# A change to a kernel

A Trainium2 kernel in raw Bass. Each change is traced through the code before it is run; then its result is given, and at the end why.

## The inputs

From the reference program:

~~~python
kernel_name = 'mk_decoder_preln_d2_seqx_r8_54b733'
~~~

The reference program's inputs, by name, type and shape:

~~~text
x: float32 [64, 64, 128]
ctx_1024: float32 [64, 64, 128]
mask_1x1xSxS2_bk0: bool [1, 1, 64, 64]
L0_attn_w_dw: float32 [128, 3]
L0_attn_w_pw: float32 [128, 128]
L0_attn_w_qkv: float32 [384, 128]
L0_attn_w_o: float32 [128, 128]
L0_attn_w_gate: float32 [128, 128]
L0_attn_b_gate: float32 [128]
L0_attn_ln_g: float32 [128]
L0_attn_ln_b: float32 [128]
L0_attn_w_moe_gate: float32 [4, 128]
L0_attn_w1: float32 [4, 512, 128]
L0_attn_b1: float32 [4, 512]
L0_attn_w2: float32 [4, 128, 512]
L0_attn_b2: float32 [4, 128]
L0_xattn_g1: float32 [128]
L0_xattn_b1: float32 [128]
L0_xattn_g2: float32 [128]
L0_xattn_b2: float32 [128]
L0_xattn_Wq: float32 [128, 1024]
L0_xattn_Wkv: float32 [128, 2048]
L0_xattn_Wout: float32 [1024, 128]
L0_ffn_router_w: float32 [8, 128]
L0_ffn_rg: float32 [8, 128, 512]
L0_ffn_ru: float32 [8, 128, 512]
L0_ffn_rd: float32 [8, 512, 128]
L0_ffn_sg: float32 [128, 1024]
L0_ffn_su: float32 [128, 1024]
L0_ffn_sd: float32 [1024, 128]
L1_attn_Wq: float32 [128, 128]
L1_attn_bq: float32 [128]
L1_attn_Wk: float32 [128, 128]
L1_attn_bk: float32 [128]
L1_attn_Wv: float32 [128, 128]
L1_attn_bv: float32 [128]
L1_attn_Wo: float32 [128, 128]
L1_attn_bo: float32 [128]
L1_xattn_Wq: float32 [128, 1024]
L1_xattn_Wk: float32 [128, 1024]
L1_xattn_Wv: float32 [128, 1024]
L1_xattn_Wo: float32 [1024, 128]
L1_xattn_rel_bias: float32 [16, 32]
L1_ffn_router_w: float32 [8, 128]
L1_ffn_router_b: float32 [8]
L1_ffn_expert_w: float32 [8, 128, 128]
L1_ffn_expert_b: float32 [8, 128]
~~~

## The kernel

This version passes the check below. Parts that the changes do not touch are left out, as marked.

~~~python
from contextlib import ExitStack
import concourse.bass as bass
from concourse import mybir
import numpy as np
F32 = mybir.dt.float32
U32 = mybir.dt.uint32
U8 = mybir.dt.uint8
ALU = mybir.AluOpType
ACT = mybir.ActivationFunctionType
AX = mybir.AxisListType
P = 128
D = 128
SEQ = 64
NSEQ = 64
TOKENS = NSEQ * SEQ
TILES = TOKENS // P
# ... lines 17 to 21 left out
HP = H // 2
# ... lines 23 to 45 left out
def over(ap, axis, count):
    shape = list(ap.shape)
    return ap.unsqueeze(axis).broadcast_to(shape[:axis] + [count] + shape[axis:])
# ... lines 49 to 57 left out
        self.stats = sem(name + "_stats")
        self.var = sem(name + "_var")
        self.rstd = sem(name + "_rstd")
        self.normed = sem(name + "_normed")
def step_of(g, d):
    return g, d
def count(step, per, extra):
    g, d = step
    return per * g + (per * d + extra)
# ... lines 67 to 79 left out
def is_first(step):
    return isinstance(step[0], int) and step[1] == 0
def later(step, n):
    return step_of(step[0], step[1] + n)
def norm_stats(dve, m, step, src, sem, count_of_norms, before, tiles=2):
    total = tiles * count_of_norms
# ... lines 86 to 93 left out
def norm_root(pool, m, step, sem, count_of_norms, before, tiles=2):
    pool.wait_ge(sem.var, count(step, count_of_norms, before + 1))
    pool.tensor_tensor(m.rstd[:, 0:tiles], m.var_eps[:, 0:tiles], m.minus_half[:, 0:tiles], ALU.pow).then_inc(sem.rstd, 1)
def norm_apply(dve, m, step, src, dst, sem, count_of_norms, before, tiles=2):
# ... lines 98 to 104 left out
    l.NORMS = 3
# ... lines 106 to 114 left out
    l.ln = NormSemaphores(sem, "ln")
# ... lines 116 to 149 left out
def linear_attention(nc, m, latent):
# ... lines 151 to 159 left out
    with ExitStack() as ctx:
# ... lines 161 to 187 left out
        top = sb("top", [P, GT])
# ... lines 189 to 197 left out
        ln = NormSemaphores(sem, "ln")
# ... lines 199 to 212 left out
        exp_ready = sem("exp_ready")
# ... lines 214 to 218 left out
        inverse_ready = sem("inverse_ready")
# ... lines 220 to 665 left out
def latent_attention(nc, m, latent):
# ... lines 667 to 670 left out
    KEYS = 2 * SEQ
    UNITS = 8
    UP = HP // 2
    PROJ = HP
    NORMS = 3
    LEAD = 2
    LAG = 2
    with ExitStack() as ctx:
# ... lines 679 to 688 left out
        probs = sb("probs", [P, 4, UP, KEYS])
        probsT = sb("probsT", [P, 2, UP * P])
        top = sb("top", [P, 4, UP])
        total = sb("total", [P, 4, UP])
# ... lines 693 to 695 left out
        ln, kv_turned, kvT_ready = latent.ln, latent.kv_turned, latent.kvT_ready
# ... lines 697 to 702 left out
        top_ready = sem("top_ready")
        less_top = sem("less_top")
        exp_ready = sem("exp_ready")
        sum_ready = sem("sum_ready")
        inverse_ready = sem("inverse_ready")
# ... lines 708 to 719 left out
        def exists(step):
            return not isinstance(step[0], int) or step[0] + step[1] >= 0
# ... lines 722 to 724 left out
        with nc.Block() as block:
            @block.tensor
            def _(pe):
                def turn_inputs(step):
                    pe.wait_ge(ln.normed, count(step, 2 * NORMS, 2 * NORMS))
                    reach(pe, kv_ready, count(step, 1, 0))
                    for n, src in enumerate((cn, lat)):
                        for t in range(2):
                            mm = pe.transpose(bank(IN_BANK)[:, NS * n + P * t:NS * n + P * t + P], src[:, t, :],
                                              w["ident"][:])
                    mm.then_inc(kv_turned, 1)
# ... lines 736 to 740 left out
                def projection(step, k, n):
                    if n == 0:
                        pe.wait_ge(kvT_ready, count(step, 2, 2))
                    reach(pe, q_ready, count(step, PROJ, n - 1))
                    for a in range(2):
                        mm = pe.matmul(bank(PROJ_BANK + n % 2)[:, NS * a:NS * a + NS], qk_fold[:, 2 * n + a, :],
                                       kvT[:, k, :, SEQ:], start=True, stop=True)
                    mm.then_inc(proj_done, 1)
# ... lines 749 to 777 left out
                def turn_share(share):
                    pe.wait_ge(lns.normed, count(share, 2, 2))
# ... lines 780 to 782 left out
                def body(step, k, ahead):
                    share = later(step, -LAG)
                    for s in range(UNITS if ahead >= 0 else 4):
                        here, before = ahead >= 0, not is_first(step)
# ... lines 787 to 813 left out
            def _(act):
# ... lines 815 to 817 left out
                def copy(step, k, n):
                    act.wait_ge(proj_done, count(step, PROJ, n + 1))
                    act.activation(qT[:, k, :, 2 * n:2 * n + 2, :].rearrange("p s a q -> p a s q"),
                                   bank(PROJ_BANK + n % 2).rearrange("p (a s q) -> p a s q", a=2, q=SEQ), ACT.Copy)\
                        .then_inc(q_ready, 1)
# ... lines 823 to 826 left out
                def body(step, k, ahead):
                    share = later(step, -LAG)
                    for s in range(UNITS if ahead >= 0 else 4):
                        here, before = ahead >= 0, not is_first(step)
# ... lines 831 to 837 left out
                        if here:
                            act.wait_ge(less_top, count(step, UNITS, s + 1))
                            act.activation(probs[:, s % 4], probs[:, s % 4], ACT.Exp, scale=DHX ** -0.5)\
                                .then_inc(exp_ready, 1)
# ... lines 842 to 861 left out
            def _(pool):
# ... lines 863 to 869 left out
                def body(step, k, ahead):
                    for s in range(UNITS if ahead >= 0 else 1):
                        if s >= 1 or not is_first(step):
                            u = s - 1
                            pool.wait_ge(inverse_ready, count(step, UNITS, u + 1))
# ... lines 875 to 888 left out
            def _(dve):
# ... lines 890 to 903 left out
                def body(step, k, ahead):
                    for s in range(UNITS if ahead >= 0 else 5):
                        here, before = ahead >= 0, not is_first(step)
                        if here and s >= 1 or before and s < 1:
                            u = s - 1
                            dve.wait_ge(exp_ready, count(step, UNITS, u + 1))
                            dve.tensor_reduce(total[:, u % 4], probs[:, u % 4], AX.X, ALU.add).then_inc(sum_ready, 1)
                            dve.wait_ge(sum_ready, count(step, UNITS, u + 1))
                            dve.reciprocal(total[:, u % 4], total[:, u % 4]).then_inc(inverse_ready, 1)
                        if here:
                            scores = bank(s % 2).rearrange("p (h k) -> p h k", k=KEYS)
                            dve.wait_ge(scores_done, count(step, UNITS, s + 1))
                            dve.tensor_reduce(top[:, s % 4], scores, AX.X, ALU.max).then_inc(top_ready, 1)
                            reach(dve, probs_turned, count(step, UNITS, s - 3))
                            dve.wait_ge(top_ready, count(step, UNITS, s + 1))
                            dve.tensor_tensor(probs[:, s % 4], scores, over(top[:, s % 4], 2, KEYS), ALU.subtract)\
                                .then_inc(less_top, 1)
# ... lines 921 to 944 left out
def route_and_share(nc, m):
    w = m.w
    T = TILES
    UNITS = FS * GROUPS
# ... lines 949 to 951 left out
    with ExitStack() as ctx:
# ... lines 953 to 961 left out
        top = sb("top", [P, T])
        ranked = sb("ranked", [P, 2, T])
        pair_sum = sb("pair_sum", [P, T])
        first = sb("first", [P, T])
# ... lines 966 to 968 left out
        summed = sb("summed", [P, E1, T])
# ... lines 970 to 982 left out
        ln = NormSemaphores(sem, "ln")
# ... lines 984 to 992 left out
        exp_ready = sem("exp_ready")
# ... lines 994 to 1002 left out
        with nc.Block() as block:
# ... lines 1004 to 1012 left out
            def _(pe):
                pe.wait_ge(m.loaded_shared, 32)
                def turn_last():
                    pe.wait_ge(ln.normed, LAST)
# ... lines 1017 to 1075 left out
            def _(act):
                for n in range(UNITS):
# ... lines 1078 to 1087 left out
                    if n == 6:
                        act.wait_ge(routed, BELOW)
                        act.activation(prob[:], prob[:], ACT.Exp).then_inc(exp_ready, 1)
# ... lines 1091 to 1107 left out
            def _(dve):
# ... lines 1109 to 1116 left out
                def scale_logits(part):
# ... lines 1118 to 1125 left out
                    if part == 2:
                        dve.wait_ge(logits_done, 1)
                        dve.wait_ge(rms_ready, 1)
                        dve.tensor_tensor(prob[:], bank(ROUTE_BANK)[:, 0:E1 * T].rearrange("p (t e) -> p e t", e=E1),
                                          over(inverse_rms[:], 1, E1), ALU.mult).then_inc(routed, 1)
                def softmax(part):
                    if part == 0:
                        done(4)
                        dve.tensor_reduce(top[:], prob[:].rearrange(by_expert), AX.X, ALU.max).then_inc(routed, 1)
                        done(5)
                        dve.tensor_tensor(prob[:], prob[:], over(top[:], 1, E1), ALU.subtract).then_inc(routed, 1)
                    if part == 1:
                        dve.wait_ge(exp_ready, 1)
                        dve.tensor_reduce(top[:], prob[:].rearrange(by_expert), AX.X, ALU.add).then_inc(routed, 1)
                        done(7)
                        dve.reciprocal(top[:], top[:]).then_inc(routed, 1)
                    if part == 2:
                        done(8)
                        dve.tensor_tensor(prob[:], prob[:], over(top[:], 1, E1), ALU.mult).then_inc(routed, 1)
                def pick(part, j, values, made):
                    if part == 0:
                        done(made)
                        dve.tensor_reduce(ranked[:, j, :], values[:].rearrange(by_expert), AX.X, ALU.max).then_inc(routed, 1)
                    if part == 1:
                        done(made + 1)
                        dve.tensor_tensor(equal[:], values[:], over(ranked[:, j, :], 1, E1), ALU.is_equal).then_inc(routed, 1)
                        done(made + 2)
                        dve.tensor_tensor(equal[:], equal[:], over(w["left_ids"][:], 2, T), ALU.mult).then_inc(routed, 1)
                    if part == 2:
                        done(made + 3)
                        dve.tensor_reduce(first[:], equal[:].rearrange(by_expert), AX.X, ALU.max).then_inc(routed, 1)
                        done(made + 4)
                        dve.tensor_tensor(chosen[:, j], equal[:], over(first[:], 1, E1), ALU.is_equal).then_inc(routed, 1)
# ... lines 1159 to 1162 left out
                def weigh(part):
# ... lines 1164 to 1167 left out
                    if part == 1:
                        done(22)
                        dve.reciprocal(pair_sum[:], pair_sum[:]).then_inc(routed, 1)
                        done(23)
                        dve.tensor_tensor(m.pair_weights[:], ranked[:], over(pair_sum[:], 1, 2), ALU.mult).then_inc(routed, 1)
                def place(part):
                    if part == 0:
# ... lines 1175 to 1178 left out
                        dve.tensor_tensor(summed[:], summed[:], counts, ALU.subtract).then_inc(routed, 1)
                    if part == 1:
                        done(26)
                        dve.tensor_tensor(summed[:], summed[:], within, ALU.add).then_inc(routed, 1)
                        done(27)
                        dve.tensor_scalar(beyond[:], summed[:], float(CAP), float(4 * SLOTS), ALU.is_ge, ALU.mult).then_inc(routed, 1)
                    if part == 2:
                        dve.tensor_tensor(slot[:], summed[:], over(w["expert_base"][:], 2, T), ALU.add).then_inc(routed, 1)
                        done(29)
                        dve.tensor_tensor(slot[:], slot[:], beyond[:], ALU.add).then_inc(routed, 1)
                    if part == 3:
                        done(30)
                        dve.tensor_tensor(pair_slot[:], chosen[:], over(slot[:], 1, 2), ALU.mult).then_inc(routed, 1)
# ... lines 1192 to 1256 left out
    UNITS = 2 * FR
# ... lines 1258 to 1380 left out
    b.ln = NormSemaphores(sem, "ln")
# ... lines 1382 to 1389 left out
def causal_attention(nc, m, biased):
# ... lines 1391 to 1394 left out
    UNITS = 2
# ... lines 1396 to 1403 left out
    with ExitStack() as ctx:
# ... lines 1405 to 1418 left out
        probs = sb("probs", [P, 2, 2 * HP, SEQ])
        probsT = sb("probsT", [P, 2, 2, J, P])
        top = sb("top", [P, 2, 2 * HP])
# ... lines 1422 to 1428 left out
        ln = NormSemaphores(sem, "ln")
# ... lines 1430 to 1447 left out
        top_ready = sem("top_ready")
        less_top = sem("less_top")
        exp_ready = sem("exp_ready")
# ... lines 1451 to 1453 left out
        inverse_ready = sem("inverse_ready")
# ... lines 1455 to 1477 left out
        with nc.Block() as block:
            @block.sync
            def _(sp):
# ... lines 1481 to 1485 left out
                for par in range(2):
                    sp.dma_start(m.skewed[par].rearrange("h (r e) -> h r e", e=OFFSETS),
                                 over(by_offset[:, OFFSETS * par:OFFSETS * par + OFFSETS], 1, SEQ)).then_inc(offsets_stored, 16)
# ... lines 1489 to 1495 left out
            def _(pe):
# ... lines 1497 to 1520 left out
                def next_rows():
                    pe.wait_ge(biased.ln.normed, NEXT_NORMS)
# ... lines 1523 to 1525 left out
                def next_queries(n):
                    if n == 0:
                        pe.wait_ge(biased.in_ready, 1)
                    if n == 1:
                        pe.wait_ge(less_top, UNITS * STEPS)
# ... lines 1531 to 1533 left out
                def next_inputs():
                    pe.wait_ge(biased.ln.normed, 2 * NEXT_NORMS)
# ... lines 1536 to 1541 left out
                def turn_rows(step, k):
                    pe.wait_ge(ln.normed, count(step, 2, 2))
# ... lines 1544 to 1579 left out
                def turn(step, u, b):
                    if b == 0:
                        pe.wait_ge(exp_ready, count(step, UNITS, u + 1))
                    reach(pe, probsT_ready, count(step, 2 * UNITS, 2 * u + b))
                    for j in range(J):
                        at = 2 * QP * j + QP * b
                        mm = pe.transpose(bank(TURN_BANK)[:, P * j:P * j + P],
                                          probs[:, u, at:at + QP, :].rearrange("p a k -> p (a k)"), w["ident"][:])
# ... lines 1588 to 1615 left out
                def body(step, k, ahead):
                    here, before = ahead >= 0, has(step, 1)
                    if not before or ahead == 0:
                        score_inputs(step, 0)
                    if here:
# ... lines 1621 to 1627 left out
                    if not here:
# ... lines 1629 to 1638 left out
                    if not here:
                        next_queries(2)
                    if here:
# ... lines 1642 to 1650 left out
                    if here:
# ... lines 1652 to 1658 left out
                    if not here:
# ... lines 1660 to 1679 left out
            def _(act):
# ... lines 1681 to 1708 left out
                def exp(step, u):
                    act.wait_ge(less_top, count(step, UNITS, u + 1))
                    act.activation(probs[:, u], probs[:, u], ACT.Exp, scale=float(DH0) ** -0.5).then_inc(exp_ready, 1)
# ... lines 1712 to 1717 left out
                def body(step, k, ahead):
                    here, before = ahead >= 0, has(step, 1)
# ... lines 1720 to 1725 left out
                    if here:
                        exp(step, 0)
# ... lines 1728 to 1736 left out
                    if here:
# ... lines 1738 to 1740 left out
                        exp(step, 1)
                    if ahead == 0:
                        copy_next_q(0)
                    if not here:
# ... lines 1745 to 1753 left out
                act.activation(tiles_of(out_bias[0:1, :]), over(bank(1)[0:1, 0:D], 1, 2), ACT.Copy).then_inc(out_bias_ready, 1)
# ... lines 1755 to 1765 left out
            def _(pool):
# ... lines 1767 to 1775 left out
                def weigh(step):
                    rows = got[:, step % 2].rearrange("p (j t) d -> p j t d", j=2)
                    pool.wait_ge(gathered[step % 2], 16 * PAIRS * (step // 2 + 1))
                    pool.tensor_tensor(rows, rows, over(m.pair_weights[:, :, 2 * step:2 * step + 2], 3, D), ALU.mult)\
# ... lines 1780 to 1784 left out
                def add_pairs(step):
                    out = m.X[:, 2 * step:2 * step + 2, :]
# ... lines 1787 to 1792 left out
                def root(step):
                    norm_root(pool, m, step_of(0, step), ln, 1, 0)
# ... lines 1795 to 1823 left out
                for first in range(2):
                    norm_root(pool, m, step_of(0, first), biased.ln, 1, 0, NEXT_NORMS)
            @block.vector
            def _(dve):
                def row(step):
                    return lambda t: m.X[:, bass.ds(count(step, 2, t), 1), :]
                def next_tile(first):
                    return lambda t: m.X[:, 2 * first + t % 2, :]
                def next_stats(first):
                    norm_stats(dve, m, step_of(0, first), next_tile(first), biased.ln, 1, 0, NEXT_NORMS)
                def next_normed(first):
                    reach(dve, biased.in_turned, first)
                    norm_apply(dve, m, step_of(0, first), next_tile(first), lambda t: biased.xn[:, t, :], biased.ln, 1, 0, NEXT_NORMS)
# ... lines 1837 to 1839 left out
                def scale_mask():
# ... lines 1841 to 1843 left out
                    dve.tensor_scalar(hidden[:], mask[:], 1.0, -LOWEST, ALU.subtract, ALU.mult).then_inc(bias_step, 1)
                    dve.tensor_scalar(biased.scaled_mask[:], mask[:], DHX ** -0.5, None, ALU.mult).then_inc(bias_step, 1)
                def mask_bias():
                    dve.wait_ge(bias_loaded, 32)
                    dve.tensor_tensor(biased.bias[:], m.bias_values[:].rearrange("p (h k) -> p h k", h=HP), over(mask[:], 1, HP),
                                      ALU.mult).then_inc(bias_step, 1)
                    dve.wait_ge(bias_step, 4)
                    dve.tensor_tensor(biased.bias[:], biased.bias[:], over(hidden[:], 1, HP), ALU.add).then_inc(biased.bias_ready, 1)
                def stats(step):
                    dve.wait_ge(combined, count(step, ADDS, ADDS))
                    norm_stats(dve, m, step, row(step), ln, 1, 0)
                def normed(step):
                    reach(dve, hT_turned, count(step, 1, 0))
                    norm_apply(dve, m, step, row(step), lambda t: xn[:, t, :], ln, 1, 0)
                def softmax(step, u):
# ... lines 1859 to 1862 left out
                    dve.tensor_reduce(top[:, u].rearrange("p (g n) -> p g n", g=QUARTERS), scores, AX.X, ALU.max).then_inc(top_ready, 1)
                    reach(dve, probs_turned, count(step, 2 * UNITS, 2 * u - 2))
                    dve.wait_ge(top_ready, count(step, UNITS, u + 1))
                    dve.tensor_tensor(by_quarter(probs[:, u]), scores, by_quarter(over(top[:, u], 2, SEQ)), ALU.subtract)\
                        .then_inc(less_top, 1)
                def normalise(step, k):
                    dve.wait_ge(attn_done, count(step, UNITS, UNITS))
                    dve.reciprocal(rden[:], bank(ATTN_BANK)[:, NS:]).then_inc(inverse_ready, 1)
                    dve.wait_ge(inverse_ready, count(step, 1, 1))
                    dve.tensor_tensor(attnT[:], bank(ATTN_BANK)[:, 0:NS], rden[:], ALU.mult).then_inc(attn_ready, 1)
                def add(step):
                    dve.wait_ge(out_done, count(step, 1, 1))
                    out = m.X[:, bass.ds(count(step, 2, 0), 2), :]
                    dve.tensor_tensor(out, bank(ROW_BANK)[:, 0:NS].rearrange("p (t n) -> p t n", n=P), out, ALU.add)\
                        .then_inc(x_added, 1)
                def body(step, k, ahead):
                    here, before = ahead >= 0, has(step, 1)
                    if not here:
                        copy_next_q(1)
                    if here:
                        softmax(step, 0)
                    if ahead >= 2:
                        stats(later(step, 2))
# ... lines 1886 to 1889 left out
                    if here:
                        softmax(step, 1)
                    if ahead >= 2:
                        normed(later(step, 2))
                    if ahead in (0, 1):
                        next_stats(1 - ahead)
                    if not here:
# ... lines 1897 to 1903 left out
                    if not here:
# ... lines 1905 to 1911 left out
                for first in range(2):
                    stats(step_of(0, first))
                    normed(step_of(0, first))
                run_steps(dve, STEPS, body, DEPTH, LEAD)
                dve.wait_ge(x_added, STEPS)
def biased_attention(nc, m, b):
# ... lines 1918 to 1920 left out
    UNITS = 4
    UH = HP // 2
    PROJ = 12
    COPIES = PROJ // 2
    PER_SLOT = PROJ // UNITS
    NORMS = 4
    LEAD = 3
    LAG = 2
    with ExitStack() as ctx:
# ... lines 1930 to 1939 left out
        probs = sb("probs", [P, 4, UH, 2, SEQ])
        probsT = sb("probsT", [P, 2, UH, P])
        top = sb("top", [P, 4, 2 * UH])
        total = sb("total", [P, 4, 2 * UH])
# ... lines 1944 to 1946 left out
        ln, bias_ready, in_turned, in_ready = b.ln, b.bias_ready, b.in_turned, b.in_ready
# ... lines 1948 to 1951 left out
        biased = sem("biased")
        top_ready = sem("top_ready")
        less_top = sem("less_top")
        exp_ready = sem("exp_ready")
        sum_ready = sem("sum_ready")
        inverse_ready = sem("inverse_ready")
# ... lines 1958 to 1977 left out
            return v[k][:, (n - 8) // 2, N * (n % 2):N * (n % 2 + 1)]
        def proj_bank(n):
            return bank(b.proj_banks[n % 2])
        def exists(step):
# ... lines 1982 to 1987 stand in the diff
                pe.wait_ge(m.loaded_biased, 32)
                pe.wait_ge(m.loaded_top, 16)
                def turn_inputs(step):
                    pe.wait_ge(ln.normed, count(step, NORMS, NORMS))
                    pe.wait_ge(rows_ready, count(step, 1, -1))
                    copied(pe, step, -2)
                    for n, src in enumerate((xn, rows)):
                        for t in range(2):
                            mm = pe.transpose(proj_bank(0)[:, NS * n + P * t:NS * n + P * t + P], src[:, t, :],
                                              w["ident"][:])
                    mm.then_inc(in_turned, 1)
                def projection(step, n):
                    if n == 0:
                        pe.wait_ge(in_ready, count(step, 1, 1))
                    copied(pe, step, n - 2)
                    if n < 8:
                        tokens = inT[:, n // 4, :].rearrange("p (t b q) -> p b t q", t=2, b=2)
                        for h in range(4):
                            at = DHX * (4 * (n % 4) + h)
                            for seq in range(2):
                                mm = pe.matmul(proj_bank(n)[SEQ * seq:SEQ * seq + SEQ, P * h:P * h + P],
                                               (w["bq"], w["bk"])[n // 4][:, at:at + DHX], tokens[:, seq], start=True, stop=True)
                    else:
                        t = (n - 8) // 2
                        mm = pe.matmul(proj_bank(n), inT[:, 1, P * t:P * t + P], w["bv1"][:, N * (n % 2):N * (n % 2 + 1)],
                                       start=True, stop=True)
                    mm.then_inc(proj_done, 1)
# ... lines 2015 to 2025 left out
                def turn(step, u):
                    reach(pe, probs_ready, count(step, UNITS, u + 1))
                    reach(pe, probsT_ready, count(step, UNITS, u))
                    for n in range(UH):
                        mm = pe.transpose(bank(TURN_BANK)[:, P * n:P * n + P],
                                          probs[:, u % 4, n].rearrange("p b k -> p (b k)"), w["ident"][:])
# ... lines 2032 to 2054 left out
                def turn_top(top):
                    without_inputs = max(top[0] + top[1] + LAG + 2 - STEPS, 0)
                    pe.wait_ge(ln.normed, count(top, NORMS, NORMS * (LAG + 3) - 2) - 2 * without_inputs)
# ... lines 2058 to 2065 left out
                                       topT[:, t, :], w["router1"][:], start=True, stop=True)
                    mm.then_inc(top_logits_done, 1)
                def body(step, k, ahead):
                    here, before = ahead >= 0, not is_first(step)
# ... lines 2070 to 2083 stand in the diff
                                pe.wait_ge(topT_ready, count(top, 1, 1))
                            project(later(step, -1), s // 2)
                        if s == 3 and exists(top):
# ... lines 2087 to 2104 stand in the diff
                turn_top(step_of(0, STEPS - 1))
                top_logits(step_of(0, STEPS - 1))
            @block.scalar
            def _(act):
                def inputs(step):
                    act.wait_ge(in_turned, count(step, 1, 1))
                    act.activation(inT[:].rearrange("p a n -> p (a n)"), proj_bank(0), ACT.Copy).then_inc(in_ready, 1)
                def copy(step, k, n):
# ... lines 2113 to 2118 stand in the diff
                    act.activation(topT[:], tiles_of(bank(OUT_BANK)[:, NS:]), ACT.Copy).then_inc(topT_ready, 1)
                def body(step, k, ahead):
                    here, before = ahead >= 0, not is_first(step)
# ... lines 2122 to 2139 stand in the diff
                            u = s - 3
                            t, half = unit(u)
                            act.wait_ge(attn_done, count(step, UNITS, u + 1))
                            if half == 0:
                                reach(act, out_done, count(later(step, 0 if u >= 0 else -1), 2, t - 1))
# ... lines 2145 to 2160 stand in the diff
                    pool.wait_ge(topT_ready, count(top, 1, 1))
                    reach(pool, keep_begun, count(top, 1, 0))
                    pool.tensor_tensor(m.pool_spare[:, 0, :], m.minus_half[:], m.minus_half[:], ALU.add).then_inc(keep_begun, 1)
                    pool.tensor_copy(m.turned_rows[:, bass.ds(count(top, 2, 0), 2), :], topT[:]).then_inc(topT_kept, 1)
                def add_bias(step, u):
                    part = bias[:, UH * (u % 2):UH * (u % 2) + UH, :]
                    pool.wait_ge(masked, count(step, UNITS, u + 1))
                    pool.tensor_tensor(probs[:, u % 4], probs[:, u % 4], over(part, 2, 2), ALU.add).then_inc(biased, 1)
                def body(step, k, ahead):
                    if ahead < 0:
                        keep_top(later(step, -LAG - 1))
# ... lines 2172 to 2190 stand in the diff
                keep_top(step_of(0, STEPS - 2))
                keep_top(step_of(0, STEPS - 1))
            @block.vector
            def _(dve):
                dve.wait_ge(m.loaded_top, 16)
                def row(step):
                    def tile(t):
# ... lines 2198 to 2200 left out
                        return m.X[:, bass.ds(count(src, 2, t % 2), 1), :]
                    return tile
                def stats(step):
                    top = later(step, -2 - LAG)
                    if exists(top):
                        dve.wait_ge(x_added, count(top, 1, 1))
                    norm_stats(dve, m, step, row(step), ln, 1, 0, NORMS)
                def normed(step, tiles):
                    top = later(step, -2 - LAG)
                    dve.wait_ge(ln.rstd, count(step, 1, 1))
                    if 0 in tiles:
                        if isinstance(step[0], int) and step[0] + step[1] >= STEPS:
                            return
                        reach(dve, in_turned, count(step, 1, 0))
                    if 2 in tiles and exists(top):
                        reach(dve, top_turned, count(top, 1, 0))
                    for t in tiles:
                        dve.tensor_scalar(xn[:, t, :], row(step)(t), m.mean_var[:, t, 0:1], m.rstd[:, t:t + 1],
                                          ALU.subtract, ALU.mult).then_inc(ln.normed, 1)
                def mask_scores(step, u):
                    dve.wait_ge(scores_done, count(step, UNITS, u + 1))
                    reach(dve, probs_turned, count(step, UNITS, u - 3))
                    dve.tensor_tensor(probs[:, u % 4].rearrange("p n b k -> p b n k"),
                                      m.ps[:, 0:2, 0:UH * SEQ].rearrange("p b (n k) -> p b n k", k=SEQ),
                                      over(over(scaled_mask[:], 1, UH), 1, 2), ALU.mult).then_inc(masked, 1)
                def top_scores(top):
                    dve.wait_ge(top_logits_done, count(top, 1, 1))
                    dve.tensor_tensor(m.top_logits[:, bass.ds(count(top, 2, 0), 2), :],
                                      bank(OUT_BANK)[:, NS:NS + 2 * E1].rearrange("p (t e) -> p t e", e=E1),
                                      over(w["router_b"][:], 1, 2), ALU.add).then_inc(top_logits_ready, 1)
                def copy(step, k, n):
# ... lines 2232 to 2267 stand in the diff
                            dve.wait_ge(out_done, count(step, 2, 0))
                            out = m.X[:, bass.ds(count(step, 2, -2), 2), :]
                            dve.tensor_tensor(out, bank(OUT_BANK)[:, 0:NS].rearrange("p (t n) -> p t n", n=P), out, ALU.add)\
                                .then_inc(x_added, 1)
                run_steps(dve, STEPS, body, lead=LEAD)
                stats(step_of(0, STEPS + LAG + 1))
                normed(step_of(0, STEPS + LAG + 1), (2, 3))
                top_scores(step_of(0, STEPS - 1))
                dve.wait_ge(top_logits_ready, STEPS)
def top_expert(nc, m):
# ... lines 2278 to 2280 left out
    with ExitStack() as ctx:
# ... lines 2282 to 2286 left out
        top = sb("top", [P, TILES])
        total = sb("total", [P, TILES])
        first = sb("first", [P, TILES])
# ... lines 2290 to 2292 left out
        summed = sb("summed", [P, 2, D])
# ... lines 2294 to 2297 left out
        exp_ready = sem("exp_ready")
# ... lines 2299 to 2314 left out
        with nc.Block() as block:
            @block.sync
            def _(sp):
                rows = m.out.rearrange("(t p) d -> p t d", p=P)
                for g in range(GROUPS):
                    sp.wait_ge(added, 2 * g + 2)
                    sp.wait_ge(pool_added, 2 * g + 2)
                    sp.dma_start(rows[:, GT * g:GT * g + GT, :], m.X[:, GT * g:GT * g + GT, :]).then_inc(out_stored, 16)
# ... lines 2323 to 2359 left out
            def _(act):
# ... lines 2361 to 2376 left out
                act.activation(prob[:], prob[:], ACT.Exp).then_inc(exp_ready, 1)
# ... lines 2378 to 2386 left out
            def _(pool):
                for n in range(TILES // 2):
# ... lines 2389 to 2398 left out
                    pool.tensor_tensor(m.X[:, t:t + 1, :], m.X[:, t:t + 1, :], buf[:, 0:1, :], ALU.add).then_inc(pool_added, 1)
            @block.vector
            def _(dve):
                def route():
                    lg = m.top_logits
                    dve.tensor_reduce(top[:], lg[:], AX.X, ALU.max).then_inc(routed, 1)
                    dve.wait_ge(routed, 1)
                    dve.tensor_tensor(prob[:], lg[:], over(top[:], 2, E1), ALU.subtract).then_inc(routed, 1)
                    dve.wait_ge(exp_ready, 1)
                    dve.tensor_reduce(top[:], prob[:], AX.X, ALU.max).then_inc(routed, 1)
                    dve.tensor_reduce(total[:], prob[:], AX.X, ALU.add).then_inc(routed, 1)
                    dve.wait_ge(routed, 3)
                    dve.tensor_tensor(chosen[:], prob[:], over(top[:], 2, E1), ALU.is_equal).then_inc(routed, 1)
                    dve.wait_ge(routed, 4)
                    dve.reciprocal(total[:], total[:]).then_inc(routed, 1)
                    dve.wait_ge(routed, 5)
                    dve.tensor_tensor(prob[:], chosen[:], over(w["left_ids"][:], 1, TILES), ALU.mult).then_inc(routed, 1)
                    dve.wait_ge(routed, 7)
                    dve.tensor_reduce(first[:], prob[:], AX.X, ALU.max).then_inc(routed, 1)
                    dve.tensor_tensor(top[:], top[:], total[:], ALU.mult).then_inc(routed, 1)
                    dve.wait_ge(routed, 8)
                    dve.tensor_tensor(chosen[:], prob[:], over(first[:], 2, E1), ALU.is_equal).then_inc(reduced, 1)
                    dve.wait_ge(routed, 9)
                    dve.wait_ge(reduced, 1)
                    dve.tensor_tensor(chosen[:], chosen[:], over(top[:], 2, E1), ALU.mult).then_inc(routed, 1)
                    dve.wait_ge(routed, ROUTED)
                def add_experts(n):
                    t = 2 * n
                    dve.wait_ge(experts_done, t + 1)
                    dve.tensor_tensor(products[:, n % 2], experts(t), over(chosen[:, t, :], 2, D), ALU.mult).then_inc(multiplied, 1)
                    dve.wait_ge(multiplied, n + 1)
                    dve.tensor_reduce(summed[:, n % 2, :], products[:, n % 2].rearrange("p e d -> p d e"), AX.X, ALU.add)\
                        .then_inc(reduced, 1)
                    dve.wait_ge(reduced, n + 2)
                    row = m.X[:, t, :]
                    dve.tensor_tensor(row, row, summed[:, n % 2, :], ALU.add).then_inc(added, 1)
                route()
                for g in range(GROUPS):
# ... lines 2437 to 2439 left out
                    rows = m.X[:, GT * g:GT * g + GT, :]
# ... lines 2441 to 2458 left out
def decoder(nc, dram, out):
    with ExitStack() as ctx:
# ... lines 2461 to 2467 left out
        m.X = sb("X", [P, TILES, D])
# ... lines 2469 to 2492 left out
        for pack, parts in PACKS.items():
# ... lines 2494 to 2500 left out
            for name, shape in parts:
# ... lines 2502 to 2505 left out
                elif len(shape) == 3:
# ... lines 2507 to 2529 left out
        with nc.Block() as block:
            @block.sync
            def _(sp):
                x_rows = dram["x"].rearrange("(t p) d -> p t d", p=P)
                sp.dma_start(m.X[:, 0:GT, :], x_rows[:, 0:GT, :]).then_inc(m.loaded_x, 16)
                sp.dma_start(packed["constants"][:], dram["constants"]).then_inc(m.loaded_constants, 16)
                sp.dma_start(packed["linear"][:], dram["linear"]).then_inc(m.loaded_linear, 16)
                sp.dma_start(m.X[:, GT:, :], x_rows[:, GT:, :]).then_inc(m.loaded_x_rest, 16)
# ... lines 2538 to 2541 left out
        with ExitStack() as first:
            latent = latent_buffers(nc, m, first)
# ... lines 2544 to 2647 left out
def kernel(**inputs):
# ... lines 2649 to 2651 left out
    arrays = {name: np.ascontiguousarray(x) for name, x in
              layouts({name: np.asarray(x) for name, x in inputs.items()}).items()}
# ... lines 2654 to 2659 left out
~~~

## The check

Each version is built for the chip and then run in the instruction-level simulator with its race detector on. The run must end, and the outputs must be finite and agree with the reference within bounds. A version can fail by a data race, a semaphore race, a deadlock, NaN or inf, wrong values, a read of memory that it has not written, or a refusal by the build. The simulator fills memory that was never written with NaN and refuses most reads of bytes that still belong to an earlier tile.

## Change 1, to the kernel above

~~~diff
--- before.py
+++ after.py
@@ -1982,6 +1982,8 @@
             return not isinstance(step[0], int) or step[0] + step[1] >= 0
         def by_head(u):
             return probs[:, u % 4].rearrange("p h b k -> p (h b) k")
+        def softmax_late(step, ahead, s):
+            return not (s == 0 and is_first(step)) and (ahead >= 1 or ahead == 0 and s == 0)
         with nc.Block() as block:
             @block.tensor
             def _(pe):
@@ -2070,14 +2072,15 @@
                     top = later(step, -LAG)
                     for s in range(UNITS):
                         if ahead >= 1:
-                            projection(later(step, 1), PER_SLOT * s)
+                            for n in range(PER_SLOT):
+                                projection(later(step, 1), PER_SLOT * s + n)
                         if s == 0 and ahead == 0:
                             copied(pe, step, PROJ - 2)
                             copied(pe, step, PROJ - 1)
                         if ahead == 0:
                             reach(pe, masked, count(step, UNITS, s))
                             score(k, s)
-                        if s == 2 and exists(top):
+                        if s == 3 and exists(top):
                             turn_top(top)
                         if before and s % 2:
                             if s == 3 and exists(top):
@@ -2087,18 +2090,13 @@
                             top_logits(top)
                         if here and s >= 2 or before and s < 2:
                             turn(step, s - 2)
+                        if s == UNITS - 1 and ahead >= 2:
+                            turn_inputs(later(step, 2))
                         if ahead >= 1:
                             reach(pe, masked, count(step, UNITS, s))
-                            projection(later(step, 1), PER_SLOT * s + 1)
                             score(k, s)
-                        attends = here and s >= 3 or before and s < 3
-                        if attends:
+                        if here and s >= 3 or before and s < 3:
                             attendable(step, s - 3)
-                        if ahead >= 1:
-                            projection(later(step, 1), PER_SLOT * s + 2)
-                        if s == UNITS - 1 and ahead >= 2:
-                            turn_inputs(later(step, 2))
-                        if attends:
                             attend(k if s >= 3 else 1 - k, s - 3)
                 for n in range(STEPS + 1):
                     body(step_of(0, n), n % 2, min(2, STEPS - 1 - n))
@@ -2113,6 +2111,9 @@
                     if n % 2 == 0:
                         act.wait_ge(proj_done, count(step, PROJ, n + 1))
                         act.activation(projected(k, n), proj_bank(n), ACT.Copy).then_inc(proj_even, 1)
+                def exp(step, u):
+                    act.wait_ge(less_top, count(step, UNITS, u + 1))
+                    act.activation(probs[:, u % 4], probs[:, u % 4], ACT.Exp).then_inc(exp_ready, 1)
                 def top_rows(top):
                     act.wait_ge(top_turned, count(top, 1, 1))
                     reach(act, topT_kept, count(top, 1, 0))
@@ -2122,18 +2123,18 @@
                     top = later(step, -LAG)
                     for s in range(UNITS):
                         if ahead >= 1:
-                            copy(later(step, 1), 1 - k, PER_SLOT * s)
-                        if s == 2 and exists(top):
+                            for n in range(PER_SLOT):
+                                copy(later(step, 1), 1 - k, PER_SLOT * s + n)
+                        if s == 3 and exists(top):
                             top_rows(top)
+                        if softmax_late(step, ahead, s):
+                            exp(step, s - 1)
                         if here and s >= 2 or before and s < 2:
                             u = s - 2
                             act.wait_ge(probs_turned, count(step, UNITS, u + 1))
                             reach(act, attn_done, count(step, UNITS, u - 1))
                             act.activation(probsT[:, u % 2].rearrange("p a n -> p (a n)"), bank(TURN_BANK), ACT.Copy)\
                                 .then_inc(probsT_ready, 1)
-                        if ahead >= 1:
-                            copy(later(step, 1), 1 - k, PER_SLOT * s + 1)
-                            copy(later(step, 1), 1 - k, PER_SLOT * s + 2)
                         if s == UNITS - 1 and ahead >= 2:
                             inputs(later(step, 2))
                         if here and s >= 3 or before and s < 3:
@@ -2145,16 +2146,14 @@
                             act.activation(attnT[:, t, UH * half:UH * half + UH, :].rearrange("p h (b q) -> p b h q", q=SEQ),
                                            m.ps[:, ATTN_BANK:ATTN_BANK + 2, 0:UH * SEQ].rearrange("p b (h q) -> p b h q", q=SEQ),
                                            ACT.Copy).then_inc(attn_ready, 1)
-                        if here:
-                            act.wait_ge(less_top, count(step, UNITS, s + 1))
-                            act.activation(probs[:, s % 4], probs[:, s % 4], ACT.Exp).then_inc(exp_ready, 1)
+                        if ahead == 0:
+                            exp(step, s)
                 run_steps(act, STEPS, body, lead=LEAD)
                 top_rows(step_of(0, STEPS - 1))
             @block.gpsimd
             def _(pool):
                 pool.wait_ge(m.loaded_ctx, 16)
-                def inputs(step):
-                    norm_root(pool, m, step, ln, 1, 0, NORMS)
+                def input_rows(step):
                     reach(pool, in_turned, count(step, 1, 0))
                     pool.tensor_copy(rows[:], m.C[:, bass.ds(count(step, 2, 0), 2), :]).then_inc(rows_ready, 1)
                 def keep_top(top):
@@ -2172,19 +2171,22 @@
                     for s in range(UNITS if ahead >= 0 else 1):
                         if s == 0 and ahead >= 0 and exists(later(step, -LAG - 1)):
                             keep_top(later(step, -LAG - 1))
-                        if ahead == 0:
+                        first = ahead == 0 or s % 2 == 0
+                        if s == 1 and ahead >= 1 or s == 0 and ahead < 0:
+                            norm_root(pool, m, later(step, 2), ln, 1, 0, NORMS)
+                        if ahead >= 0 and first:
                             add_bias(step, s)
                         if s >= 1 or not is_first(step):
                             u = s - 1
                             pool.wait_ge(inverse_ready, count(step, UNITS, u + 1))
                             pool.tensor_tensor(by_head(u), by_head(u), over(total[:, u % 4], 2, SEQ), ALU.mult)\
                                 .then_inc(probs_ready, 1)
-                        if ahead >= 1:
+                        if ahead >= 0 and not first:
                             add_bias(step, s)
-                        if ahead >= 2 and s == 0:
-                            inputs(later(step, 2))
-                        elif s == 0:
+                        if s == 1 and ahead == 0:
                             norm_root(pool, m, later(step, 2), ln, 1, 0, NORMS)
+                        if s == 1 and ahead >= 2:
+                            input_rows(later(step, 2))
                 pool.wait_ge(bias_ready, 1)
                 run_steps(pool, STEPS, body, lead=LEAD)
                 norm_root(pool, m, step_of(0, STEPS + LAG + 1), ln, 1, 0, NORMS)
@@ -2232,36 +2234,53 @@
                     if n % 2:
                         dve.wait_ge(proj_done, count(step, PROJ, n + 1))
                         dve.tensor_copy(projected(k, n), proj_bank(n)).then_inc(proj_odd, 1)
+                def summed(step, u):
+                    dve.wait_ge(exp_ready, count(step, UNITS, u + 1))
+                    dve.tensor_reduce(total[:, u % 4], by_head(u), AX.X, ALU.add).then_inc(sum_ready, 1)
+                    dve.wait_ge(sum_ready, count(step, UNITS, u + 1))
+                    dve.reciprocal(total[:, u % 4], total[:, u % 4]).then_inc(inverse_ready, 1)
+                def less(step, u):
+                    dve.wait_ge(biased, count(step, UNITS, u + 1))
+                    dve.tensor_reduce(top[:, u % 4], by_head(u), AX.X, ALU.max).then_inc(top_ready, 1)
+                    dve.wait_ge(top_ready, count(step, UNITS, u + 1))
+                    dve.tensor_tensor(by_head(u), by_head(u), over(top[:, u % 4], 2, SEQ), ALU.subtract).then_inc(less_top, 1)
                 def body(step, k, ahead):
                     here, before = ahead >= 0, not is_first(step)
                     for s in range(UNITS):
+                        if s == 2 and ahead >= 0:
+                            normed(later(step, 2), (2, 3))
                         if ahead >= 1:
                             copy(later(step, 1), 1 - k, PER_SLOT * s)
+                        if s == 3 and ahead >= 1:
+                            summed(step, 1)
+                            copy(later(step, 1), 1 - k, PER_SLOT * s + 1)
+                        if s == 2 and ahead >= 1:
+                            copy(later(step, 1), 1 - k, PER_SLOT * s + 1)
+                        if softmax_late(step, ahead, s):
+                            less(step, s - 1)
+                        if s < 2 and ahead >= 1:
+                            copy(later(step, 1), 1 - k, PER_SLOT * s + 1)
+                        if ahead >= 1:
+                            copy(later(step, 1), 1 - k, PER_SLOT * s + 2)
+                        if s == 1 and ahead >= 1:
+                            stats(later(step, 2))
+                        if s == 3 and ahead >= 1:
+                            normed(later(step, 2), (0, 1))
+                            summed(step, 2)
+                        if ahead == 0 or s % 2 == 0 and ahead >= 1:
+                            mask_scores(step, s)
+                        if ahead == 0 and s or s == 0 and before:
+                            summed(step, s - 1)
+                        if ahead >= 1 and s == 1:
+                            summed(step, 0)
+                        if s % 2 and ahead >= 1:
+                            mask_scores(step, s)
+                        if s == 0 and ahead < 0 or s == 1 and ahead == 0:
+                            stats(later(step, 2))
+                        if s == 1 and ahead < 0:
+                            normed(later(step, 2), (2, 3))
                         if ahead == 0:
-                            mask_scores(step, s)
-                        if here and s >= 1 or before and s < 1:
-                            u = s - 1
-                            dve.wait_ge(exp_ready, count(step, UNITS, u + 1))
-                            dve.tensor_reduce(total[:, u % 4], by_head(u), AX.X, ALU.add).then_inc(sum_ready, 1)
-                            dve.wait_ge(sum_ready, count(step, UNITS, u + 1))
-                            dve.reciprocal(total[:, u % 4], total[:, u % 4]).then_inc(inverse_ready, 1)
-                        if ahead >= 1:
-                            copy(later(step, 1), 1 - k, PER_SLOT * s + 1)
-                        if s == 1:
-                            normed(later(step, 2), (2, 3))
-                        if ahead >= 1:
-                            mask_scores(step, s)
-                            copy(later(step, 1), 1 - k, PER_SLOT * s + 2)
-                        if s == 0:
-                            stats(later(step, 2))
-                        if s == 1:
-                            normed(later(step, 2), (0, 1))
-                        if here:
-                            dve.wait_ge(biased, count(step, UNITS, s + 1))
-                            dve.tensor_reduce(top[:, s % 4], by_head(s), AX.X, ALU.max).then_inc(top_ready, 1)
-                            dve.wait_ge(top_ready, count(step, UNITS, s + 1))
-                            dve.tensor_tensor(by_head(s), by_head(s), over(top[:, s % 4], 2, SEQ), ALU.subtract)\
-                                .then_inc(less_top, 1)
+                            less(step, s)
                         if s == 3 and exists(later(step, -LAG)):
                             top_scores(later(step, -LAG))
                         if s == 3 and before:
~~~

### Trace

1. The hunks, all in `biased_attention`, in order.
 - `softmax_late`: new helper, true for the late softmax of unit s-1. It is false at slot 0 of the first step and when `ahead` < 0.
 - PE `body`: the three projections of a slot (proj banks, `proj_done`) move to the slot's front. `turn_top` (OUT_BANK) moves from s=2 to s=3. `turn_inputs` (proj bank 0) moves before the score.
 - ACT `exp`: new helper on `less_top`, `exp_ready`, `probs`.
 - ACT `body`: copies move to the front, `top_rows` moves to s=3, `exp(step, s-1)` comes before the `probsT` copy, and `exp(step, s)` stays only at ahead 0.
 - Pool: `inputs` becomes `input_rows` (`rows`, `rows_ready`), and `norm_root` becomes separate.
 - Pool `body`: the order of `add_bias` and the weighting alternates by slot parity.
 - DVE: `summed` and `less` become helpers. `stats`, `normed`, `mask_scores` and the copies are reordered.

2. Names. `less` reads `top[:, u % 4]`. The printed locals named `top` are inside `stats`, `normed` and the PE/ACT bodies, so `less` gets the SBUF tile. `biased` is the semaphore from `biased = sem("biased")`. With u = -1, `u % 4` is 3 and `count(step, UNITS, 0)` is 4·step, which is unit 3 of the step before.

3. Is every unit handled once? At ahead ≥ 1, DVE runs `less(-1)` at s=0 (not in the first step), then `less(0)`, `less(1)`, `less(2)` at s=1..3. `summed(-1)` is at s=0, `summed(0)` at s=1, `summed(1)` and `summed(2)` at s=3. At ahead 0, s=0 runs `less(-1)`, `summed(-1)`, `less(0)`; later slots run `summed(s-1)` and `less(s)`. At ahead -1, only `summed(-1)` remains. ACT's `exp` follows the same pattern as `less`. No unit is missed or doubled, and the increments stay in unit order.

4. DVE order at ahead ≥ 1 (even copies are ACT's):
 - s0: `less(-1)`, copy 1, mask 0, `summed(-1)`.
 - s1: copy 3, `less(0)`, copy 5, `stats(step+2)`, `summed(0)`, mask 1.
 - s2: `normed (2,3)`, copy 7, `less(1)`, mask 2.
 - s3: copy 9, `summed(1)`, `less(2)`, copy 11, `normed (0,1)`, `summed(2)`, mask 3, top scores, add.
 Pool: s0 `keep_top` (once step-3 exists), bias 0, weight -1; s1 root, weight 0, bias 1, rows; s2 bias 2, weight 1; s3 weight 2, bias 3.

5. Deadlock at s=0? `less(-1)` needs bias 3 of the step before. Pool gives it after weight 2 and mask 3, both supplied in the preceding DVE body. PE projects 0, 1, 2: projection 0 needs `in_ready`, produced by ACT at the preceding s=3, and projection 2 needs ACT's copy 0. `turn(-2)` needs weight 2, already made. Score 0 then frees mask 0, and pool's bias 0 follows. `summed(-1)` needs `exp(-1)`, which ACT reaches after copy 2. Closed: no wait goes back to a later line of its own engine.

6. s=1 and s=2. Projection 3 needs copy 1 (DVE s0); projection 5 needs copy 3, the first item of DVE s1. `less(0)` needs bias 0; `exp(0)` follows ACT's copy 4. `stats` precedes `summed(0)`, and pool's root waits only on `var`. Pool's weight 0 then has `summed(0)`, and bias 1 has mask 1. PE's `turn(-1)` needs weight -1 from pool s0, so score 1 is reachable. At s2, `normed (2,3)` has the root from pool s1, `less(1)` has bias 1, and mask 2 waits on score 2 after `turn(0)`, whose weight 0 is done. This closes too.

7. s=3 is the tight slot. Projection 11 waits for copy 9, first in DVE s3. `turn_top` waits for 4·step+10 of `ln.normed`, which is 4·(step+2)+2, exactly `normed (2,3)` at s2. PE waits for `topT_ready`; ACT runs `top_rows` after copy 10, which needs only projection 10. `turn(1)` needs weight 1, which needs `summed(1)`, which needs `exp(1)` of ACT s2. `turn_inputs(step+2)` needs 4·step+12, so both `normed` pairs. Before `(0,1)` DVE needs `less(2)` on bias 2, and pool issues bias 2 before weight 1. Can mask 3 hold `normed`? No: `normed` and `summed(2)` come first, and mask 3 then waits for score 3 after `turn_inputs`. ACT does `exp(2)` and the `probsT` copy of unit 1 before `inputs`, so `turn(1)` and `in_turned` both serve it. No cycle.

8. Tail. For n = STEPS-1, `stats` at s=1 follows `summed(0)`, and pool's root follows weight 0; `normed (2,3)` at s=2 has its rstd. `(0,1)` is no longer called there, and the old call returned for step ≥ STEPS. The `turn_top` count loses 2 per absent input: 4·STEPS-4+10-2 = 4·STEPS+4, and the supply is 4·STEPS + 2 + 2. For n = STEPS, pool runs the root first and then weight -1, while DVE runs `summed(-1)` and then `stats`. Pool's root waits for `stats`, which does not need weight -1. `exp(-1)` was already done at ahead 0. Closed.

9. Buffer reuse. `rows` is rewritten for step+2 after `in_turned` ≥ step+2, so `turn_inputs(step+1)` has read it. PE then needs `rows_ready` ≥ step+1; in body 0 that is 1, given by the first `input_rows`. `xn` pair (2,3) waits for the previous top turn, and pair (0,1) for the previous input turn. `m.rstd` is rewritten after `var` of step+2; the reads in `normed` for step+1 are earlier in DVE's queue, which the Trainium skill's TensorE page calls strict FIFO. `var_eps` is rewritten after DVE has waited for `rstd`.

10. `probs` has four slots. `mask_scores` waits for `probs_turned` of count(step, 4, u-3), so unit u-4 has left its slot. For u = 3 that is 4·step, met by `turn(-1)` at s=1. `total` and `top` are rewritten after that chain. The in-place bias, subtract, exp, sum and weighting of one unit remain chained by `masked`, `biased`, `less_top`, `exp_ready`, `inverse_ready`.

11. Does copy 8, now at the front of ACT s=2, overwrite `v` while `attend(1 - k, -1)` reads it? Copy 8 writes `v[1-k][:, 0, first half]`. The unit attended is 3 of the step before. `unit(u)` is not printed, but `t, half` index `attnT` the same way, and units in order (0,0), (0,1), (1,0), (1,1) make unit 3 read the slice of copy 11. Projection 8 already preceded this attend before the change. Copies 9 to 11 follow s=3 projections, issued after that attend; matmuls complete in program order per the skill. q and k of parity 1-k were last read by score 3 of the preceding body.

12. PSUM. The proj banks: projection n waits for copy n-2, and `turn_inputs` waits `copied(pe, step, -2)`, copy 10 of step+1, before bank 0. DVE's read of copy 11 is in the other bank. OUT_BANK: `turn_top` at s3 follows `ln.normed`, which DVE raised after last step's add and top scores. ACT's read is fenced by `topT_ready` before `project(…, 1)`. DVE reads it after `top_logits_done` and `out_done`, with no later PE write to that bank in the body. Score banks are fenced by `masked`. The bank × quadrant rule of the PSUM page is kept. Hidden waits inside `project` and `turn_top` are untouched by the diff.

13. `topT`: `top_rows(step-2)` waits for `topT_kept` ≥ step-2, and pool keeps step-3 at s=0 of this body, its `topT_ready` given at s=3 of the body before. The final `keep_top(STEPS-2)` has body STEPS's `top_rows`.

14. No fault was met. The riskiest new access is `turn_inputs` ahead of score 3, with DVE's `normed (0,1)` behind `less(2)`; `first = ahead == 0 or s % 2 == 0` closes it by putting bias 2 before weight 1. Residual doubt lies in `run_steps` and `unit`, which are left out. The forecast is a pass.

Verdict before the run: it passes the check (chance of passing: 85 in 100).

### Result

The version passed the check. It also gave the right result on a Trainium2 chip.

## Why change 1 passed

A near version deadlocked:

~~~text
DeadlockException: Deadlock detected!
simulate(): machine quiescent with 29 timeline(s) still parked — deadlock:
  core 0 I-10520: parked on SemWait { wait: SyncWait { sync_type: semaphore, id: 174, ant_name: Some("ba_probs_ready"), wait_mode: sem_ge_imm, wait_value: Some(2), wait_reg: None }, receive_overhead_ns: 12 }
  core 0 I-14769: parked on SemWait { wait: SyncWait { sync_type: semaphore, id: 170, ant_name: Some("ba_less_top"), wait_mode: sem_ge_imm, wait_value: Some(3), wait_reg: None }, receive_overhead_ns: 8 }
[cut]
~~~

From that version to this one:

~~~diff
--- before.py
+++ after.py
@@ -2253,5 +2253,5 @@
                             copy(later(step, 1), 1 - k, PER_SLOT * s)
                         if s == 3 and ahead >= 1:
-                            summed(step, s - 1)
+                            summed(step, 1)
                             copy(later(step, 1), 1 - k, PER_SLOT * s + 1)
                         if s == 2 and ahead >= 1:
@@ -2267,4 +2267,5 @@
                         if s == 3 and ahead >= 1:
                             normed(later(step, 2), (0, 1))
+                            summed(step, 2)
                         if ahead == 0 or s % 2 == 0 and ahead >= 1:
                             mask_scores(step, s)
~~~

The tightest place is DVE's slot 3 in bodies with `ahead >= 1`. ACT's `exp(step, 2)` waits for `less_top` 4·step+3. Pool's weighting of unit 1, and so PE's `turn(step, 1)`, waits for the inverse that `summed(step, 1)` makes.

The passing order is copy 9, `summed(step, 1)`, `less(step, 2)`, copy 11, `normed(later(step, 2), (0, 1))`, `summed(step, 2)`, mask 3. `summed(step, 1)` needs only `exp(step, 1)` of ACT's slot 2. `less(step, 2)` needs bias 2, which Pool issues before weight 1. Both sums can therefore finish.

In the near version `summed(step, s - 1)` at s = 3 means unit 2. DVE then waits for `exp_ready` 3 in front of the `less(step, 2)` that must feed it, and unit 1 is never summed. The message shows both ends at step 0: `ba_less_top` parked at 3, the wait of `exp(step, 2)`, and `ba_probs_ready` parked at 2, the wait of `turn(step, 1)`. DVE's own wait is in the cut part, so its place is likely, not shown.

The rule comes from the code: no wait may precede, on its own queue, the instruction that leads to its increment.

The trace in hindsight. The forecast was right. Steps 3, 4 and 7 decided it: step 3 puts `summed(1)` and `summed(2)` both in slot 3, step 4 sets `less(2)` between them, and step 7 follows `turn(1)` back through weight 1 to `exp(1)`. Step 14 gives a wrong closing line: it credits the Pool order that puts bias 2 first. `summed(step, 1)` stands before `less(step, 2)` on DVE and does not depend on bias 2, so weight 1 could finish even in front of bias 2. The near run shows that the place of the sums relative to `less(step, 2)` is what decides. Step 11 guessed the order of `unit`, and step 12 rested on the left-out `copied` and `project` and on the part of `turn_top` that is not printed. The pass settles the doubt about `run_steps` and `unit` for this run, and the right result on the chip was given separately.

To carry over. When a softmax pipeline is delayed by one slot, list per engine which unit each call handles in each slot; check that every unit is summed once and that no sum stands before the subtract that feeds its exponential.
